# A change to a kernel

A Trainium2 kernel in raw Bass. Each change is traced through the code before it is run; then its result is given, and at the end why.

## The inputs

From the reference program:

~~~python
kernel_name = 'mk_vit_tower_d2_tok_img1024_r4_d17c4e'
~~~

The reference program's inputs, by name, type and shape:

~~~text
x: float32 [16, 3, 96, 96]
L0_tok_W: float32 [256, 768]
L0_tok_b: float32 [256]
L0_tok_cls_token: float32 [1, 1, 256]
L0_tok_pos_embed: float32 [1, 37, 256]
L0_attn_W_kv: float32 [256, 64]
L0_attn_g_kv: float32 [64]
L0_attn_W_kdec: float32 [64, 256]
L0_attn_W_vdec: float32 [64, 256]
L0_attn_W_q: float32 [256, 128]
L0_attn_W_qdec: float32 [128, 256]
L0_attn_W_krope: float32 [256, 512]
L0_attn_W_qrope: float32 [128, 512]
L0_attn_W_o: float32 [256, 256]
L0_ffn_shared_up: float32 [1, 256, 1024]
L0_ffn_shared_down: float32 [1, 1024, 256]
L0_ffn_routed_up: float32 [8, 256, 1024]
L0_ffn_routed_down: float32 [8, 1024, 256]
L0_ffn_router_w: float32 [256, 8]
L1_attn_w_in: float32 [256, 256]
L1_attn_w_x: float32 [256, 96]
L1_attn_w_dt: float32 [64, 256]
L1_attn_b_dt: float32 [256]
L1_attn_A_log: float32 [256, 16]
L1_attn_Dp: float32 [256]
L1_ffn_gate_weight: float32 [64, 256]
L1_ffn_e_bias: float32 [64]
L1_ffn_w1: float32 [64, 128, 256]
L1_ffn_w2: float32 [64, 256, 128]
L1_ffn_w3: float32 [64, 128, 256]
L1_ffn_shared_gate: float32 [256, 256]
L1_ffn_shared_up: float32 [256, 256]
L1_ffn_shared_down: float32 [256, 256]
~~~

## The kernel

This version passes the check below. Parts that the changes do not touch are left out, as marked.

~~~python
from contextlib import ExitStack
import numpy as np
import concourse.bass as bass
from concourse import mybir
F32 = mybir.dt.float32
BF16 = mybir.dt.bfloat16
ALU = mybir.AluOpType
ACT = mybir.ActivationFunctionType
AX = mybir.AxisListType
P = 128
B = 16
T = 37
NT = B * T
# ... lines 14 to 21 left out
NH, HD, RD = 16, 16, 32
R_KV, R_Q = 64, 128
SCALE = float(HD + RD) ** -0.5
IMGS = 3
GR = IMGS * T
GROUPS = [(g * GR, min(GR, NT - g * GR)) for g in range(-(-NT // GR))]
NG = len(GROUPS)
MASKED = -1e30
PROBS = 4
SCR_ROPE = 16 * NT + NG * NH * 32 + 2 * NT + 2 * NT + 4 * P
# ... lines 32 to 73 left out
def vit_tower(nc, A, out):
    ctx = ExitStack()
    with ctx:
        def sb(name, shape, dt=F32):
            return ctx.enter_context(nc.sbuf_tensor(name, shape, dt))
        def sem(name):
            return ctx.enter_context(nc.semaphore(name))
        PS = ctx.enter_context(nc.psum_tensor("PS", [P, 8, 512], F32))
# ... lines 82 to 89 left out
        ident = sb("ident", [P, P])
# ... lines 91 to 93 left out
        maskb = sb("maskb", [GR, 4, GR], BF16)
        before = sb("before", [P, 8, 8])
# ... lines 96 to 138 left out
        cls_rows = scratch[:, NTILE * D:2 * NTILE * D].rearrange("p (t d) -> p t d", t=NTILE)
        (qk, vpad, OT, kvn, qc, wkac, rt) = views(
            (P, (2, 4, 2, NT)), (GR, (NG, NH, 32)), (P, (2, NT)), (R_KV, (NT,)), (P, (NT,)), (R_KV, (4, P)),
            (P, (2, 4, NT)))
        rope_at = SCR_ROPE
        prob = scratch[0:GR, rope_at:rope_at + PROBS * 8 * GR].rearrange("p (b h n) -> p b h n", b=PROBS, h=8)
        probT = scratch[0:GR, rope_at + PROBS * 8 * GR:rope_at + (PROBS + 4) * 8 * GR].rearrange("p (b h n) -> p b h n", b=4, h=8)
        assert rope_at + (PROBS + 4) * 8 * GR <= SCR
        rt_c = w0dn[:, 0:2, :, :].rearrange("p s f d -> p (s f d)")[:, 0:4 * NT].rearrange("p (j n) -> p j n", j=4)
        wkar = w0flat[:, 0:1024].rearrange("p (c m n) -> p c m n", c=2, m=4)
        wkbr = w0flat[:, 1024:1536].rearrange("p (c m n) -> p c m n", c=2, m=2)
        wqa = w0flat[:, 1536:2048].rearrange("p (m n) -> p m n", m=4)
        wqb = w0flat[:, 2048:2304].rearrange("p (m n) -> p m n", m=2)
        ropeq = w0flat[:, 2304:2304 + 6 * T].rearrange("p (j t) -> p j t", j=6)
        kvrow = w0flat[:, 2560:2560 + NTILE * R_KV].rearrange("p (t r) -> p t r", t=NTILE)
        kvsq = w0flat[:, 2880:2880 + NTILE * R_KV].rearrange("p (t r) -> p t r", t=NTILE)
        ssq = sb("ssq", [P, NTILE])
        rms = sb("rms", [P, NTILE])
# ... lines 157 to 162 stand in the diff
        by_expert = nc.dram_tensor("by_expert", (NIT0, 2, HS, D), F32, kind="Internal").ap()
        rows_by_expert = by_expert.rearrange("i j p d -> (i j p) d")
        zeros = sb("zeros", [P, D])
        chosen0b = sb("chosen0b", [P, NTILE, 8], BF16)
        nitems = sb("nitems", [P, 8])
        in_reach = sb("in_reach", [P, SLOTS0, NTILE, K0])
        slot_in = sb("slot_in", [P, SLOTS0, NTILE])
        oh0 = sb("oh0", [P, SLOTS0, NTILE, TS], BF16)
        found0 = sb("found0", [HS, SLOTS0, 2])
        idx0 = sb("idx0", [HS, SLOTS0, 2], mybir.dt.uint32)
        xrow = nc.dram_tensor("xrow", (NT, D), F32, kind="Internal").ap()
        sized = sb("sized", [P, 2, 8])
        nitems2 = sb("nitems2", [P, 2, 8])
        upto_items = sb("upto_items", [P, 2, 8])
        first_slot = sb("first_slot", [P, 2, 8])
        first_row = sb("first_row", [P, 2, 8])
        ones16 = sb("ones16", [P, 16])
        slot_of = sb("slot_of", [P, NTILE, 8])
# ... lines 181 to 210 left out
        zerosb = sb("zerosb", [P, 512], BF16)
        w1s = sb("w1s", [P, SLOTS1, W1C])
        (silu_g, hT1, posm1, xe1, xeT1, ysp, hTs, sgs, acc_sb) = views(
            (P, (2, FIRST)), (P, (SLOTS1, NT)), (P, (NTILE, NR1 + 1)), (P, (2, 2, XGW)), (P, (2, 2 * MC)), (P, (2, D)),
            (P, (2, MC)), (P, (2, MC)), (P, (2, NTILE, D)))
        wsp = w0dn[:, :, :, :].rearrange("p s f d -> p (s f d)")[:, 0:GROUP * W1C].rearrange("p (q w) -> p q w", q=GROUP)
        oh = sb("oh", [P, 2, NTILE, MC], BF16)
        iota1 = sb("iota1", [P, TS])
        negslot = sb("negslot", [P, 1])
        tokens = sb("tokens", [P, NTILE + 1, 3], BF16)
        found = sb("found", [P, 2])
        idx_nxt = sb("idx_nxt", [P, 2], mybir.dt.uint32)
        idx_cur = sb("idx_cur", [P, 2, 2], mybir.dt.uint32)
        gate_cur = sb("gate_cur", [P, 2])
        xg = nc.dram_tensor("xg", (XROWS, XGW), F32, kind="Internal").ap()
        acc = [nc.dram_tensor(f"acc{q}", (XROWS, D), F32, kind="Internal").ap() for q in range(2)]
        scores = sb("scores", [P, NTILE, NR1])
        sfc = sb("sfc", [P, NTILE, NR1])
        top8g = sb("top8g", [P, NTILE * NGRP, 8])
        gscore = sb("gscore", [P, NTILE, NGRP])
        tmp = sb("tmp", [P, NTILE, NR1])
        top8 = sb("top8", [P, NTILE, 8])
        chosen = sb("chosen", [P, NTILE, NR1])
        chosenb = sb("chosenb", [P, NTILE, NR1], BF16)
        gates1 = sb("gates1", [P, NTILE, NR1 + 2])
        validb = sb("validb", [P, NTILE], BF16)
        early_b = sb("early_b", [P, NTILE, 3], BF16)
        upto = sb("upto", [NR1, NR1])
        place = sb("place", [NR1, NS1])
        numbers = sb("numbers", [NR1, 3])
        kept = sb("kept", [NR1, 1])
        dense = sb("dense", [NR1, 3])
        active = sb("active", [NR1, 4])
        rank_n = sb("rank_n", [NR1, 4])
        onehot = sb("onehot", [NR1, NLIST])
        sums_f = sb("sums_f", [1, 6])
        loops_f = sb("loops_f", [1, 4])
        counts = sb("counts", [1, 2])
        lists = sb("lists", [1, LM_AT + 1], mybir.dt.int32)
        patch_in = [sem(f"patch_in{k}") for k in range(KP)]
        pos_in = sem("pos_in")
        attn_in = sem("attn_in")
        attn2_in = sem("attn2_in")
        route_in = sem("route_in")
        scan_in = sem("scan_in")
        embed_mm = sem("embed_mm")
        dve_step = sem("dve_step")
        act_step = sem("act_step")
        var_ready = sem("var_ready")
        std_ready = sem("std_ready")
        shift_ready, xn_ready, xn_act = sem("shift_ready"), sem("xn_ready"), sem("xn_act")
        xT_mm = sem("xT_mm")
        xT_lo = sem("xT_lo")
        xT_hi = sem("xT_hi")
        sq_rms_ready, rrms_qc_ready, kvrow_kvn_ready = (
            sem(n) for n in ("sq_rms_ready", "rrms_qc_ready", "kvrow_kvn_ready"))
        kvq_mm = sem("kvq_mm")
        rope_mm, rope_read, rope_done = sem("rope_mm"), sem("rope_read"), sem("rope_done")
# ... lines 269 to 275 stand in the diff
        route0_mm, route0_step, r0_exp = sem("route0_mm"), sem("route0_step"), sem("r0_exp")
        up_in = [sem(f"up_in{s}") for s in range(SLOTS0 + 1)]
        dn_in = [sem(f"dn_in{s}") for s in range(SLOTS0 + 1)]
        dve_zeroed = sem("dve_zeroed")
        tail_ready = sem("tail_ready")
        items_ready, slots_ready, sorted_out = sem("items_ready"), sem("slots_ready"), sem("sorted_out")
        xe_in = [sem(f"xe_in{s}") for s in range(SLOTS0)]
        y_out = [sem(f"y_out{s}") for s in range(SLOTS0)]
        yg_in = [[sem(f"yg_in{k}_{t}") for t in range(NTILE)] for k in range(K0)]
        pool_passed = sem("pool_passed")
        xeT_mm, xeT_ready = sem("xeT_mm"), sem("xeT_ready")
        yT_ready, yback_mm = sem("yT_ready"), sem("yback_mm")
        up_mm, gelu_done, y_mm, y_taken = sem("up_mm"), sem("gelu_done"), sem("y_mm"), sem("y_taken")
        late_mm = sem("late_mm")
        u_mm = sem("u_mm")
        dtw_mm, dtw_ready = sem("dtw_mm"), sem("dtw_ready")
        bc_mm, b_c_ready = sem("bc_mm"), sem("b_c_ready")
        inp_part, inp_rest = sem("inp_part"), sem("inp_rest")
        rows_out, cb_in = sem("rows_out"), [sem(f"cb_in{q}") for q in range(2)]
# ... lines 295 to 326 left out
        YT_PARTS = ((0, 3 * P), (3 * P, NT - 3 * P))
# ... lines 328 to 370 left out
        def _(sp):
# ... lines 372 to 376 left out
            sp.dma_start(ident[:, :], A["ident"]).then_inc(pos_in, 16)
# ... lines 378 to 400 left out
            for s, (a, b) in ((0, (0, part)), (1, (part, part + 3 * P)), (1, (part + 3 * P, 2 * part))):
                sp.dma_start(rows_by_expert[a:b].rearrange("(p r) d -> p r d", p=P),
                             zeros[:, :].unsqueeze(1).broadcast_to([P, (b - a) // P, D])).then_inc(y_out[s], 16)
# ... lines 404 to 435 left out
            sp.dma_start(xg[NT:XROWS, :].rearrange("(p r) d -> p (r d)", r=2).rearrange("p (q w) -> p q w", w=2 * XGW // 4),
                         zeros[0:(XROWS - NT) // 2, 0:2 * XGW // 4].unsqueeze(1).broadcast_to(
# ... lines 438 to 441 left out
            sp.dma_start(cb[:, 0:2, :], rows_c[0:2, :].unsqueeze(0).broadcast_to([P, 2, NT])).then_inc(cb_in[0], 16)
            for n in range(2, NS):
# ... lines 444 to 447 left out
                sp.dma_start(cb[:, n % CROWS, :], rows_c[n].unsqueeze(0).broadcast_to([P, NT])).then_inc(cb_in[n % 2], 16)
# ... lines 449 to 476 left out
                    if items:
                        for q in range(2):
                            load_sparse(i, 2 * s + q)
                    load_down(e, x, s)
            with sp.Fori(0, short) as i:
                load_experts(i, lambda i, s: i * 2 + (HE + s), True)
            with sp.Fori(short, wide) as i:
                load_experts(i, lambda i, s: (i - short) * 2 + (FE + 2 + s), True)
            with sp.Fori(wide, both) as i:
                load_experts(i, lambda i, s: (i - wide) * 2 + (ME + s), True)
            load_experts(both, lambda i, s: mids * 2 + (ME + s), False)
            for q in range(2):
                sp.wait_ge(acc_done[q], both * 32 + 16 * ZEROED)
                sp.dma_start(acc_sb[:, q, 0:4, :], acc[q][0:4 * P, :].rearrange("(p t) d -> p t d", t=4)).then_inc(acc_in[q], 16)
                sp.dma_start(acc_sb[0:ROWS[4], q, 4, :], acc[q][4 * P:NT, :]).then_inc(acc_in[q], 16)
            for t in (4, 0, 2):
                store_rows(sp, t, both)
            sp.wait_ge(out_done, 16 * NTILE)
# ... lines 495 to 500 stand in the diff
            return rt_c if k % 3 == 2 else rt[:, k % 3]
        @block.gpsimd
        def _(pool):
            nc.gpsimd.memset(vpad[:, :, :, :], 0.0).then_inc(pool_zeroed, 1)
            nc.gpsimd.memset(zeros[:, :], 0.0).then_inc(pool_zeroed, 1)
            for k in range(7):
                u, odd = divmod(k, 2)
                m, r = 2 * (u // 2) + odd, rope_buffer(k)
# ... lines 509 to 521 stand in the diff
                for j in range(2):
                    nc.gpsimd.indirect_dma_start(
                        xe[:, s, j * D:(j + 1) * D], None, xrow,
                        bass.IndirectOffsetOnAxis(ap=idx0[:, s, j:j + 1], axis=0)).then_inc(xe_in[s], 16)
            for s in range(SLOTS0):
                pool.wait_ge(y_out[s], ROWS_ZEROED[s])
            pool.wait_ge(items_ready, 2)
            iters0 = pool.value_load(items[0:1, ITERS_AT:ITERS_AT + 1], min_val=2, max_val=PAIRS0 + 1)
            pool.wait_ge(tail_ready, 1)
            before_last = [pool.value_load(items[0:1, BEFORE_LAST + s:BEFORE_LAST + s + 1], min_val=0,
                                           max_val=PAIRS0) for s in range(SLOTS0)]
            pool.wait_ge(xe_in[0], 32)
            pool.wait_ge(up_in[0], 16)
            for t in range(NTILE):
                for k in range(K0):
                    nc.gpsimd.indirect_dma_start(
                        rows_by_expert, bass.IndirectOffsetOnAxis(ap=slots[0:ROWS[t], k, t:t + 1], axis=0),
                        xn[0:ROWS[t], t, :], None).then_inc(sorted_out, 16)
            pool.wait_ge(sorted_out, 16 * NTILE * K0)
# ... lines 541 to 562 left out
            for q in range(2):
                for z in range(ZEROED):
                    pool.dma_start(acc[q][3 * P * z:3 * P * (z + 1), :].rearrange("(p r) d -> p r d", r=3),
                                   zeros[:, :].unsqueeze(1).broadcast_to([P, 3, D])).then_inc(acc_done[q], 16)
# ... lines 567 to 613 left out
        def _(act):
            steps = [0]
            def link(ins):
                steps[0] += 1
                ins.then_inc(act_step, 1)
                act.wait_ge(act_step, steps[0])
            def layernorm(l):
# ... lines 621 to 630 left out
                nc.scalar.copy(xT[:, 1, a * P:b * P], PS[:, XT_BANK[l] + 1, 0:(b - a) * P]).then_inc(xT_hi, 1)
            layernorm(0)
            for t in range(NTILE):
                act.wait_ge(kvq_mm, t + 1)
                nc.scalar.activation(kvsq[:, t, :], PS[:, KV_BANK[t], 0:R_KV], ACT.Square,
                                     accum_out=ssq[:, t:t + 1]).then_inc(sq_rms_ready, 1)
# ... lines 637 to 639 left out
            for t in range(NTILE):
                nc.scalar.activation(kvrow[:, t, :], PS[:, KV_BANK[t], 0:R_KV], ACT.Copy,
                                     scale=rrms[:, t:t + 1]).then_inc(kvrow_kvn_ready, 1)
            act.wait_ge(kvq_mm, NTILE + 2)
            nc.scalar.activation(kvn, PS[0:R_KV, 4:6, :].rearrange("p b n -> p (b n)")[:, 0:NT], ACT.Copy,
                                 scale=g_kv[:, 0:1]).then_inc(kvrow_kvn_ready, 1)
            act.wait_ge(pool_zeroed, 1)
            def v_of(i, g0, n, rows):
                src = PS[0:rows, V_BANK[i], (g0 % 2) * D:(g0 % 2 + n) * D].rearrange("p (g q r j d) -> p r (g q) j d", g=n, q=2, r=2, j=4)
                dst = vpad[0:rows, g0:g0 + n].rearrange("p g (q r j) c -> p r (g q) j c", q=2, r=2, j=4)
                for r in range(2):
                    last = nc.scalar.copy(dst[:, r, :, :, HD * r:HD * (r + 1)], src[:, r])
                return last
            def keep_v(i):
                act.wait_ge(v_mm, i + 1)
                if i < NG // 2 - 1:
                    v_of(i, 2 * i, 2, GR).then_inc(v_ready, 1)
                else:
                    v_of(i, 2 * i, 1, GR)
                    v_of(i, 2 * i + 1, 1, GROUPS[-1][1]).then_inc(v_ready, 1)
            keep_v(0)
            def exps_of_heads(g):
# ... lines 662 to 668 stand in the diff
                        last = nc.scalar.activation(prob[0:rows, (2 * g) % PROBS, i, 0:rows],
                                                    PS[0:rows, score_bank(g, j), (i % 4) * GR:(i % 4) * GR + rows], ACT.Exp,
                                                    bias=mx[0:rows, i:i + 1],
                                                    accum_out=rsum[0:rows, g % 2, i:i + 1])
                    last.then_inc(exp_ready, 1)
            def exps(u):
                rows = GROUPS[u // 2][1]
                p = prob[0:rows, u % PROBS, :, 0:rows]
                act.wait_ge(s_shift, u // 2 + 1)
                nc.scalar.activation(p, p, ACT.Exp).then_inc(exp_ready, 1)
            def keep_transposed(u, qs=(0, 1)):
                g, x = divmod(u, 2)
                rows = GROUPS[g][1]
                if g >= 2:
                    act.wait_ge(pv_mm, g - 1)
                for q in qs:
                    k = 2 * u + q
                    act.wait_ge(pt_mm, k + 1)
                    nc.scalar.copy(probT[0:rows, u % 4, 4 * q:4 * q + 4, 0:rows],
                                   PS[0:rows, 4 + k % 2, 0:4 * GR].rearrange("p (c n) -> p c n", c=4)[:, :, 0:rows]).then_inc(pt_ready[q], 1)
# ... lines 689 to 696 stand in the diff
                    keep_v(1)
                    keep_v(2)
                if g:
                    keep_transposed(2 * g - 1, (0,))
                exps(2 * g + 1)
                if g >= 2:
                    keep_output(g - 2)
                if g == NG - 1:
                    nc.scalar.activation(rms[:, :], ssq[:, :], ACT.Sqrt, bias=RMS_EPS, scale=1.0 / R_KV)
                keep_transposed(2 * g)
            keep_output(NG - 2)
            keep_transposed(2 * NG - 1, (0,))
            keep_output(NG - 1)
            layernorm(1)
            act.wait_ge(route0_step, 1)
            nc.scalar.activation(lg0[:, :, :], lg0[:, :, :], ACT.Exp).then_inc(r0_exp, 1)
            act.wait_ge(dtw_mm, 2)
            act.wait_ge(dve_zeroed, 2)
            nc.scalar.copy(dtlow_w[:, :], PS[0:R_DT, 5, 0:D]).then_inc(dtw_ready, 1)
            for w in range(2):
                last = nc.scalar.copy(bc_w[:, :, 32 * w:32 * w + NS],
# ... lines 718 to 738 left out
            nc.scalar.copy(dt_w[:, :, :].rearrange("p k n -> p (k n)"), PS[:, 5, :]).then_inc(dtw_ready, 1)
# ... lines 740 to 755 left out
            for n in range(NS):
                for c in range(2):
# ... lines 758 to 765 left out
                    if k == 0:
                        act.wait_ge(bc_mm, 1)
                        for m in range(2):
                            nc.scalar.copy(bT[32 * m:32 * m + NS, 0:HALF], PS[64 * m:64 * m + NS, 4 + m, 0:HALF]).then_inc(b_c_ready, 1)
                if n == 0:
                    for m in range(2):
                        nc.scalar.copy(cT[:, half(m)], PS[64 * m + 32:64 * m + 32 + NS, 4 + m, 0:HALF]).then_inc(b_c_ready, 1)
                    act.wait_ge(inp_ready, 2)
                    nc.scalar.copy(inp3[0:NS, :], inpT).then_inc(inp_part, 1)
                if n == 1:
                    act.wait_ge(inp_rest, 1)
                    nc.scalar.copy(inp3[32:32 + NS, :], rest[32:32 + NS, :]).then_inc(inp_part, 1)
                if n == 2:
                    act.wait_ge(inp_rest, 2)
                    nc.scalar.copy(inp3[64:64 + NS, :], rest[64:64 + NS, :]).then_inc(inp_part, 1)
            nc.scalar.activation(rms[:, :], ssq[:, :], ACT.Sqrt, bias=RMS_EPS, scale=1.0 / R_KV)
            act.wait_ge(yT_mm, PATCHED + 1)
            for p, (c0, width) in enumerate(YT_PARTS):
                nc.scalar.copy(du[:, 0, c0:c0 + width], PS[:, 4 + p, 0:width]).then_inc(lower_kept, 1)
            act.wait_ge(yT_mm, PATCHED + 2)
            nc.scalar.copy(du[:, 1, 0:YT_PARTS[0][1]], PS[:, 6, 0:YT_PARTS[0][1]]).then_inc(upper_kept[0], 1)
            layernorm(3)
            nc.scalar.activation(rms[:, :], ssq[:, :], ACT.Sigmoid)
            for p, (a, b) in enumerate(ROUTER_PARTS):
                n, rows = ((2, P), (1, ROWS[4]))[p]
                act.wait_ge(xn_ready, 3 * 3 + 2 + p)
                nc.scalar.copy(h[0:rows, 4 * p:4 * p + n, :].rearrange("p t d -> p (t d)"),
# ... lines 793 to 796 left out
            def silu_part(x, part, bank, n, c0, width):
                act.wait_ge(gu_mm, x * 2 + n)
                return nc.scalar.activation(silu_g[:, part, 0:width], PS[:, bank, 0:width], ACT.Silu)
            def silu_of(x, halves=(0, 1), parts=PARTS1):
                for n in halves:
                    c0, width = parts[n]
                    silu_part(x, n, 2 * n, n + 1, c0, width).then_inc(silu_ready, 1)
            def silu_of_first(x, s):
                silu_part(x, s, 2 * s, 2, 0, FIRST).then_inc(silu_ready, 2)
            def keep_items(hh, q):
                act.wait_ge(t_mm, hh * 2 + (q + 1))
                nc.scalar.copy(xeT1[:, q, :], PS[:, 6 + q, 0:2 * MC]).then_inc(xeT1_ready, 1)
# ... lines 809 to 846 left out
        def _(dve):
# ... lines 848 to 853 left out
            def link(ins):
                step(ins)
                settle()
            def layernorm(l, last_tile, first_of_last=None):
# ... lines 858 to 865 left out
                link(nc.vector.reciprocal(rstd[:, a:b], std[:, a:b]))
# ... lines 867 to 876 left out
                def normalize_last():
                    dve.wait_ge(std_ready, 2 * l + 2)
                    link(nc.vector.reciprocal(rstd[:, b:NTILE], std[:, b:NTILE]))
# ... lines 880 to 892 left out
            def rank_of(score):
                sj = score.unsqueeze(2).broadcast_to([P, NTILE, 8, 8])
                se = score.unsqueeze(3).broadcast_to([P, NTILE, 8, 8])
                step(nc.vector.tensor_tensor(cmp_gt[:, :, :, :], sj, se, ALU.is_gt))
                link(nc.vector.tensor_tensor(cmp_eq[:, :, :, :], sj, se, ALU.is_equal))
                link(nc.vector.tensor_tensor(cmp_eq[:, :, :, :].rearrange("p t e j -> p t (e j)"),
                                             cmp_eq[:, :, :, :].rearrange("p t e j -> p t (e j)"),
                                             before[:, :, :].rearrange("p e j -> p (e j)").unsqueeze(1).broadcast_to([P, NTILE, 64]),
                                             ALU.mult))
                link(nc.vector.tensor_tensor(cmp_gt[:, :, :, :], cmp_gt[:, :, :, :], cmp_eq[:, :, :, :], ALU.add))
                link(nc.vector.tensor_reduce(rank[:, :, :], cmp_gt[:, :, :, :], AX.X, ALU.add))
# ... lines 904 to 921 left out
            step(nc.vector.memset(rsum[:, :, :], 0.0))
            dve.wait_ge(sq_rms_ready, NTILE + 1)
            settle()
            nc.vector.reciprocal(rrms[:, :], rms[:, :]).then_inc(rrms_qc_ready, 1)
# ... lines 926 to 929 left out
            def rope_product(k, j, bank, tab):
                return nc.vector.tensor_tensor(
                    rope_buffer(k)[:, j, :].rearrange("p (n b t) -> p n b t", n=2, t=T),
                    PS[:, bank:bank + 2, 0:HALF].rearrange("p n (b t) -> p n b t", t=T),
                    (ropet if k % 4 >= 2 else ropeq)[:, tab, :].unsqueeze(1).unsqueeze(1).broadcast_to([P, 2, 8, T]), ALU.mult)
# ... lines 935 to 943 left out
                                dve.wait_ge(rope_done, k - 2)
                            rope_product(k, 1, bank, 2 + odd)
                            last = rope_product(k, 2, bank, 4 + odd)
                    else:
                        odd = part - 1
                        rope_product(2 * unit + odd, 0, bank, odd)
                        last = rope_product(2 * unit + odd, 3, bank, 2 + odd)
                    last.then_inc(rope_read, 1)
            dve.wait_ge(rope_read, 12)
            r = rope_buffer(7)
            nc.vector.tensor_tensor(qk[:, 1, 3, 0, :], r[:, 0, :], r[:, 1, :], ALU.subtract)
            nc.vector.tensor_tensor(qk[:, 1, 3, 1, :], r[:, 2, :], r[:, 3, :], ALU.add).then_inc(rope_add, 1)
            def scores_in(g, a, b):
                rows = GROUPS[g][1]
                return PS[0:rows, a:b, 0:4 * GR].rearrange("p j (m n) -> p j m n", m=4)[:, :, :, 0:rows]
            def shift_scores(g):
                rows = GROUPS[g][1]
                u = 2 * g + 1
                dve.wait_ge(s_mm, g + 1)
                for j in range(2):
                    bank = score_bank(g, j)
                    nc.vector.tensor_reduce(mx[0:rows, 4 * j:4 * j + 4], scores_in(g, bank, bank + 1)[:, 0], AX.X, ALU.max,
                                            negate=True).then_inc(max_ready, 1)
                m8 = mx[0:rows, 8:16].rearrange("p (j m) -> p j m", j=2)
                link(nc.vector.tensor_reduce(m8, scores_in(g, 2, 4), AX.X, ALU.max, negate=True))
                if u >= PROBS:
# ... lines 970 to 985 stand in the diff
                                        ALU.add).then_inc(h_attn, 1)
                dve.wait_ge(h_attn, t + 1)
                step(nc.vector.bn_stats(stats[:, t, :], h[:, t, :]))
            def keep_transposed(u):
                g, x = divmod(u, 2)
                rows = GROUPS[g][1]
                if g >= 2:
                    dve.wait_ge(pv_mm, g - 1)
                dve.wait_ge(pt_mm, 2 * u + 2)
                nc.vector.tensor_copy(probT[0:rows, u % 4, 4:8, 0:rows],
                                      PS[0:rows, 5, 0:4 * GR].rearrange("p (c n) -> p c n", c=4)[:, :, 0:rows]).then_inc(pt_ready[1], 1)
            for g in range(NG):
# ... lines 998 to 1008 stand in the diff
            dve.wait_ge(route0_mm, 1)
            logits = PS[:, 7, 0:NTILE * 8].rearrange("p (t e) -> p t e", t=NTILE)
            def over_e(v, n=8):
                return v[:, :].unsqueeze(2).broadcast_to([P, NTILE, n])
            link(nc.vector.tensor_reduce(r5[:, :], logits, AX.X, ALU.max))
            nc.vector.tensor_tensor(lg0[:, :, :], logits, over_e(r5), ALU.subtract).then_inc(route0_step, 1)
            dve.wait_ge(r0_exp, 1)
            link(nc.vector.tensor_reduce(r5[:, :], lg0[:, :, :], AX.X, ALU.add))
            link(nc.vector.reciprocal(r5[:, :], r5[:, :]))
            link(nc.vector.tensor_tensor(p0[:, :, :], lg0[:, :, :], over_e(r5), ALU.mult))
            dve.wait_ge(route_in, 11 * 16)
            rank_of(p0[:, :, :])
            nc.vector.scalar_tensor_tensor(chosen0b[:, :, :], rank[:, :, :], float(K0), over_e(validb), ALU.is_lt,
                                           ALU.mult).then_inc(route0_step, 1)
            for tiles in EARLY:
                a, b = tiles[0], tiles[-1] + 1
                nc.vector.tensor_tensor(h[:, a:b, :], h[:, a:b, :], xn[:, a:b, :], ALU.add).then_inc(y_taken, 1)
            step(nc.vector.tensor_tensor(h[:, LATE[0]:NTILE, :], h[:, LATE[0]:NTILE, :], xn[:, LATE[0]:NTILE, :], ALU.add))
# ... lines 1027 to 1035 left out
            link(nc.vector.tensor_tensor(nitems2[:, :, :], sized[:, :, :],
                                         nitems[:, :].unsqueeze(1).broadcast_to([P, 2, 8]), ALU.mult))
# ... lines 1038 to 1041 left out
            step(nc.vector.tensor_tensor(place2[:, :, :],
                                         place[0:1, 0:ITEMS0].rearrange("p (i s) -> p s i", s=SLOTS0)[:, 0:1, :].broadcast_to([1, 2, PAIRS0]),
                                         upto_items[0:1, :, 7:8].broadcast_to([1, 2, PAIRS0]), ALU.is_le))
            link(nc.vector.tensor_scalar(first_row[:, :, :], first_slot[:, :, :], float(TS), 1.0, ALU.mult, ALU.add))
            step(nc.vector.tensor_reduce(counts[:, 0:2], place2[:, :, :], AX.X, ALU.add))
            link(nc.vector.tensor_tensor(first_row[:, :, :], first_row[:, :, :], sized[:, :, :], ALU.mult))
            link(nc.vector.tensor_tensor(first_row[:, 0, :], first_row[:, 0, :], first_row[:, 1, :], ALU.add))
            link(nc.vector.tensor_tensor(slot_of[:, :, :], earlier0,
                                         first_row[:, 0:1, :].broadcast_to([P, NTILE, 8]), ALU.add))
# ... lines 1051 to 1060 left out
            link(nc.vector.tensor_reduce(slot_in[:, :, :], in_reach[:, :, :, :], AX.X, ALU.add))
# ... lines 1062 to 1064 left out
            def match_slots(s):
                nc.vector.tensor_tensor(oh0[:, s, :, :], iota1[:, :].unsqueeze(1).broadcast_to([P, NTILE, TS]),
                                        slot_in[:, s, :].unsqueeze(2).broadcast_to([P, NTILE, TS]),
                                        ALU.is_equal).then_inc(route0_step, 1)
            def rows_of_slots(s):
                dve.wait_ge(route0_mm, 3 + s)
                link(nc.vector.tensor_reduce(found0[:, s, :], PS[0:HS, 7, 128 + 4 * s:132 + 4 * s].rearrange("p (j c) -> p j c", j=2),
                                             AX.X, ALU.add))
                nc.vector.tensor_scalar(idx0[:, s, :], found0[:, s, :], float(NT - 1), None, ALU.min).then_inc(slots_ready, 1)
            match_slots(0)
            step(nc.vector.tensor_tensor(item_cmp[:, 0:SLOTS0, :], flat_upto[0:1, :].unsqueeze(1).broadcast_to([1, SLOTS0, 16]),
                                         place[0:1, 0:SLOTS0].unsqueeze(2).broadcast_to([1, SLOTS0, 16]), ALU.is_lt))
            settle()
            link(nc.vector.tensor_reduce(item_e[:, 0:SLOTS0], item_cmp[:, 0:SLOTS0, :], AX.X, ALU.add))
# ... lines 1079 to 1085 left out
            link(nc.vector.tensor_tensor(item_cmp[:, :, :], flat_upto[0:1, :].unsqueeze(1).broadcast_to([1, NIT0, 16]),
                                         place[0:1, 0:NIT0].unsqueeze(2).broadcast_to([1, NIT0, 16]), ALU.is_lt))
            step(nc.vector.tensor_scalar(big_f[:, :], counts[:, 0:1], 1.0, None, ALU.max))
            link(nc.vector.tensor_reduce(item_e[:, :], item_cmp[:, :, :], AX.X, ALU.add))
# ... lines 1090 to 1097 left out
            link(nc.vector.tensor_reduce(counts[:, 0:1], last_first[:, :], AX.X, ALU.max))
            link(nc.vector.tensor_scalar(cmp_items[:, :, :], place[0:1, 0:ITEMS0].rearrange("p (i s) -> p s i", s=SLOTS0),
                                         counts[:, 0:1], None, ALU.is_le))
            link(nc.vector.tensor_reduce(before_last_f[:, :], cmp_items[:, :, :], AX.X, ALU.add))
            nc.vector.tensor_copy(items[:, BEFORE_LAST:BEFORE_LAST + SLOTS0], before_last_f[:, :]).then_inc(tail_ready, 1)
            for k in range(K0):
                link(nc.vector.tensor_tensor(rank[:, :, :], slot_of[:, :, :],
                                             slots8[:, :, k:k + 1].broadcast_to([P, NTILE, 8]), ALU.is_equal))
                link(nc.vector.tensor_tensor(rank[:, :, :], rank[:, :, :], p0[:, :, :], ALU.mult))
                link(nc.vector.tensor_reduce(gate_k[:, k, :], rank[:, :, :], AX.X, ALU.add))
# ... lines 1108 to 1227 left out
            for x in (slice(c0, c0 + width) for c0, width in YT_PARTS):
                nc.vector.tensor_tensor(hc[:, 3 + (NS - 1) % 3, x], hs[:, (NS - 1) % STATES, 1, x], cb[:, (NS - 1) % CROWS, x],
                                        ALU.mult).then_inc(hc_ready, 1)
            c0, width = YT_PARTS[1]
            dve.wait_ge(yT_mm, PATCHED + 3)
            nc.vector.tensor_copy(du[:, 1, c0:c0 + width], PS[:, 7, 0:width]).then_inc(upper_kept[1], 1)
# ... lines 1234 to 1244 left out
            def hidden(x, slot, halves=(0, 1), parts=PARTS1):
                for n in halves:
                    c0, width = parts[n]
                    dve.wait_ge(silu_ready, x * 2 + (n + 1))
                    nc.vector.tensor_tensor(hT1[:, slot, c0:c0 + width], silu_g[:, n, 0:width], PS[:, 2 * n + 1, 0:width],
# ... lines 1250 to 1269 left out
            for p, (a, b) in enumerate(ROUTER_PARTS):
                dve.wait_ge(sig_ready, p + 1)
                link(nc.vector.tensor_tensor(sfc[:, a:b, :], scores[:, a:b, :],
                                             e_bias[:, :].unsqueeze(1).broadcast_to([P, b - a, NR1]), ALU.add))
                for t in range(a, b):
                    for g in range(NGRP):
                        step(nc.vector.max(top8g[:, t * NGRP + g, :], sfc[:, t, 8 * g:8 * g + 8]))
# ... lines 1277 to 1288 left out
            link(nc.vector.tensor_tensor(tmp[:, :, :].rearrange("p t (g e) -> p (t g) e", g=NGRP),
                                         sfc[:, :, :].rearrange("p t (g e) -> p (t g) e", g=NGRP),
                                         gscore[:, :, :].rearrange("p t g -> p (t g)").unsqueeze(2).broadcast_to([P, NTILE * NGRP, 8]),
                                         ALU.mult))
            for t in range(NTILE):
                step(nc.vector.max(top8[:, t, :], tmp[:, t, :]))
            settle()
            for t in range(NTILE):
                step(nc.vector.match_replace(tmp[:, t, :], top8[:, t, :], tmp[:, t, :], REMOVED))
            settle()
            nc.vector.tensor_scalar(chosenb[:, :, :], tmp[:, :, :], REMOVED, None, ALU.is_equal).then_inc(choice_ready, 1)
# ... lines 1300 to 1328 left out
            for k, n in enumerate((NDS // 2, NDM // 2, NDF // 2, NS1 // GROUP)):
                step(nc.vector.tensor_reduce(sums_f[:, k:k + 1], PS[0:1, 7, at:at + n], AX.X, ALU.add))
# ... lines 1331 to 1344 left out
            link(nc.vector.scalar_tensor_tensor(scores[:, :, :], tmp[:, :, :], REMOVED, scores[:, :, :], ALU.is_equal, ALU.mult))
            link(nc.vector.tensor_reduce(r5[:, :], scores[:, :, :], AX.X, ALU.add))
            link(nc.vector.tensor_scalar(r5[:, :], r5[:, :], 1e-20, None, ALU.add))
            link(nc.vector.reciprocal(r5[:, :], r5[:, :]))
# ... lines 1349 to 1356 left out
            step(nc.vector.scalar_tensor_tensor(chosen[:, :, :], tmp[:, :, :], REMOVED, over_e(validb, NR1), ALU.is_equal, ALU.mult))
# ... lines 1358 to 1365 left out
            def match_items(at, hh):
                for q in range(2):
# ... lines 1368 to 1370 left out
                    nc.vector.tensor_tensor(
                        oh[:, q, :, :], iota1[:, 0:MC].unsqueeze(1).broadcast_to([P, NTILE, MC]),
                        posm1[:, :, bass.ds(col, 1)].broadcast_to([P, NTILE, MC]), ALU.is_equal).then_inc(oh_ready, 1)
            def rows_of_items(n, bank=5):
                dve.wait_ge(l_mm, n)
                got = PS[:, bank, 0:6].rearrange("p (q c) -> p q c", q=2)
                nc.vector.tensor_reduce(found[:, :], got[:, :, 0:2], AX.X, ALU.add).then_inc(row_steps, 1)
# ... lines 1378 to 1463 left out
        def _(pe):
# ... lines 1465 to 1468 left out
            def transpose_xn(l, tiles, fill=0):
                for t in tiles:
                    xn_landed(pe, l, t)
                    for c in range(2):
                        bank, at = (XT_BANK[l] + c, t) if t < NTILE - 1 else (XT_BANK[l] + 2, c)
                        last = nc.tensor.transpose(PS[:, bank, at * P:(at + 1) * P],
                                                   xn[:, t, c * P:(c + 1) * P], ident[:, :])
# ... lines 1476 to 1509 left out
            for t in range(NTILE):
                pe.wait_ge(kvrow_kvn_ready, t + 1)
                last = nc.tensor.transpose(PS[0:R_KV, 4 + t // 4, (t % 4) * P:(t % 4 + 1) * P], kvrow[:, t, :], ident[:, :])
# ... lines 1513 to 1534 left out
            def scores_start(g, quads=(0, 1, 2, 3)):
                rows = GROUPS[g][1]
                for j in quads:
                    mm(PS[0:rows, score_bank(g, j), 0:4 * GR].rearrange("p (m n) -> p m n", m=4)[:, :, 0:rows], identb[0:rows, 0:rows],
                       maskb[0:rows, :, 0:rows], start=True, stop=False)
            def scores_of(g, m):
                c0, rows = GROUPS[g]
                for ab in range(2):
                    for j in range(4):
                        r = slice(32 * j, 32 * j + 32)
                        last = mm(PS[0:rows, score_bank(g, j), m * GR:m * GR + rows], qk[r, 0, m, ab, c0:c0 + rows], qk[r, 1, m, ab, c0:c0 + rows],
                                  start=False, stop=m == 3 and ab == 1)
                return last
            def next_scores(g):
# ... lines 1549 to 1551 left out
                pe.wait_ge(exp_ready, 3 * g - 2)
# ... lines 1553 to 1555 left out
                if not other:
                    pe.wait_ge(exp_ready, 3 * g - 1)
# ... lines 1558 to 1562 left out
            scores_start(0)
            for m in range(2):
                pe.wait_ge(rope_done, 3 + m)
                scores_of(0, m)
            def make_v(i):
                for g in (2 * i, 2 * i + 1):
                    c0, rows = GROUPS[g]
                    last = mm(PS[0:rows, V_BANK[i], (g % 2) * D:(g % 2 + 1) * D], kvn[:, c0:c0 + rows], wvdec[:, :],
                              start=True, stop=True)
                last.then_inc(v_mm, 1)
            pe.wait_ge(rope_read, 11)
            make_v(0)
            pe.wait_ge(rope_done, 7)
            scores_of(0, 2)
            pe.wait_ge(rope_add, 1)
            scores_of(0, 3).then_inc(s_mm, 1)
            make_v(1)
            pe.wait_ge(rope_read, 12)
# ... lines 1581 to 1587 stand in the diff
                        pe.wait_ge(pt_ready[q], u)
                    for y in range(4):
                        last = nc.tensor.transpose(PS[0:rows, 4 + k % 2, y * GR:y * GR + rows], prob[0:rows, u % PROBS, 4 * q + y, 0:rows],
                                                   ident[0:rows, 0:rows])
                    last.then_inc(pt_mm, 1)
            def times_v(g):
# ... lines 1594 to 1599 stand in the diff
                    for j in range(4):
                        last = mm(PS[32 * j:32 * j + 32, 7, (m // 2) * GR:(m // 2) * GR + rows], vpad[0:rows, g, 4 * m + j, :],
                                  probT[0:rows, (2 * g + j // 2) % 4, 4 * (j % 2) + m, 0:rows], start=m % 2 == 0, stop=m % 2 == 1)
                last.then_inc(pv_mm, 1)
            def project_out(t):
                pe.wait_ge(o_ready, t + 2)
                if t < 3:
                    if t:
                        pe.wait_ge(h_attn, t)
                else:
                    pe.wait_ge(exp_ready, 3 * NG - 1)
                for m in range(2):
                    last = mm(PS[0:ROWS[t], WO_BANK[t], 0:D], OT[:, m, t * P:t * P + ROWS[t]], wo[:, m, :], start=m == 0, stop=m == 1)
                last.then_inc(wo_mm, 1)
            def scan_low_weights():
                for e in range(2):
                    last = mm(PS[0:R_DT, 5, 0:D], w_x[:, e, 0:R_DT], w_inT[:, e, :], start=e == 0, stop=e == 1)
                last.then_inc(dtw_mm, 1)
# ... lines 1618 to 1629 left out
            for g in range(NG):
                if g + 1 < NG:
# ... lines 1632 to 1645 left out
            times_v(NG - 1)
# ... lines 1647 to 1688 left out
            def transpose_item(s, width):
                for j, n in enumerate(PART[width]):
                    for c in range(2):
                        last = nc.tensor.transpose(PS[:, 7, c * TS + j * HS:c * TS + j * HS + n],
                                                   xe[0:n, s, j * D + c * P:j * D + (c + 1) * P], ident[0:n, 0:n])
# ... lines 1694 to 1711 left out
            def rows_back(i, s):
                pe.wait_ge(y_taken, i * SLOTS0 + (2 * NE + s))
                pe.wait_ge(yT_ready, i * (SLOTS0 * 2) + (2 * s + 2))
                for c in range(2):
                    for j, n in enumerate(PART[TS]):
                        last = nc.tensor.transpose(PS[0:n, 6, j * D + c * P:j * D + (c + 1) * P],
                                                   yT[:, c, j * HS:j * HS + n], ident[:, :])
# ... lines 1719 to 1795 left out
            def add_to_yT(src, c, parts=(0, 1), start=False):
                for p in parts:
                    c0, width = YT_PARTS[p]
                    last = mm(PS[:, 4 + 2 * c + p, 0:width], ident[:, :], src[:, c0:c0 + width], start=start, stop=True,
                              skip_group_check=True)
                return last
            def add_h(c):
                for p, tiles in enumerate(((0, 1, 2), (3, 4))):
                    for t in tiles:
                        at = t * P - YT_PARTS[p][0]
                        mm(PS[:, 4 + 2 * c + p, at:at + ROWS[t]], h[0:ROWS[t], t, c * P:(c + 1) * P], ident[0:ROWS[t], 0:ROWS[t]],
                           start=False, stop=True, skip_group_check=True)
            def y_rows(c, tiles):
                for t in tiles:
                    last = nc.tensor.transpose(PS[0:ROWS[t], t // 2, (t % 2) * D + c * P:(t % 2) * D + (c + 1) * P],
                                               du[:, c, t * P:t * P + ROWS[t]], ident[:, :])
# ... lines 1812 to 1874 left out
            def expert_up_part(s, n, j, bank=None, done=1, parts=PARTS1, steps=(0, 1)):
                c0, width = parts[n]
                for c in steps:
                    w = (2 * j + c) * F1
                    last = mm(PS[:, (2 * n if bank is None else bank) + j, 0:width], w1s[:, s, w:w + F1], xT[:, c, c0:c0 + width],
# ... lines 1880 to 1939 left out
            def transpose_rows(hh, s, q):
                pe.wait_ge(xe1_in[q], hh * 16 + 16)
                pe.wait_ge(ysp_ready, hh * 2 + (q + 1))
                for c in range(2):
                    last = nc.tensor.transpose(PS[:, 6 + q, c * MC:(c + 1) * MC], xe1[:, s, q, c * P:(c + 1) * P], ident[:, :])
# ... lines 1945 to 2031 left out
def shape_constants():
    bf = np.dtype("bfloat16")
    f = np.float32
    r = np.arange(GR)
# ... lines 2036 to 2050 left out
    before = np.broadcast_to(np.tril(np.ones((8, 8), f), -1), (P, 8, 8))
# ... lines 2052 to 2061 left out
    return dict(validb=valid.astype(bf), upto=np.triu(np.ones((NR1, NR1), f)),
                early_b=np.stack([valid, early, middle], 2).astype(bf),
                place=np.ascontiguousarray(np.broadcast_to(np.arange(1, NS1 + 1, dtype=f), (NR1, NS1))),
                iota1=np.ascontiguousarray(np.broadcast_to(np.arange(1, TS + 1, dtype=f), (P, TS))),
                negslot=-(NT + np.arange(MC, dtype=f)).reshape(P, 1), tokens=tokens.astype(bf),
                numbers=np.stack([e, e + 1, np.ones(NR1, f)], 1),
                ident=np.eye(P, dtype=f), identb=np.eye(P, dtype=f).astype(bf),
                onesb=np.ones((P, P), bf), upperb=np.triu(np.ones((P, P), f), 1).astype(bf),
                maskb=np.ascontiguousarray(np.broadcast_to(np.where(ok, 0.0, MASKED).astype(f)[:, None, :], (GR, 4, GR))).astype(bf),
# ... lines 2071 to 2074 left out
def head_quads(w, a, b, at):
    o = np.zeros((w.shape[0], 4, 4, 32), w.dtype)
    w4 = w.reshape(w.shape[0], 4, 4, w.shape[1] // NH)
# ... lines 2078 to 2084 left out
def kernel(**inputs):
# ... lines 2086 to 2100 left out
    a["wo"] = I["L0_attn_W_o"].reshape(2, 2, 4, HD, D).transpose(2, 1, 3, 0, 4).reshape(P, 2, D)
    a["wvdec"] = I["L0_attn_W_vdec"]
    a["wkac"] = head_quads(I["L0_attn_W_kdec"], 0, HD, 0)
# ... lines 2104 to 2107 left out
    a["wqa"] = head_quads(I["L0_attn_W_qdec"], 0, HD, 0) + head_quads(qr, 0, 16, 16)
# ... lines 2109 to 2122 left out
    a["e_bias"] = np.broadcast_to(I["L1_ffn_e_bias"], (P, NR1))
# ... lines 2124 to 2141 left out
~~~

## The check

Each version is built for the chip and then run in the instruction-level simulator with its race detector on. The run must end, and the outputs must be finite and agree with the reference within bounds. A version can fail by a data race, a semaphore race, a deadlock, NaN or inf, wrong values, a read of memory that it has not written, or a refusal by the build. The simulator fills memory that was never written with NaN and refuses most reads of bytes that still belong to an earlier tile.

## Change 1, to the kernel above

~~~diff
--- before.py
+++ after.py
@@ -157,6 +157,7 @@
         rrms = sb("rrms", [P, NTILE])
         mx = sb("mx", [GR, NH])
         rsum = sb("rsum", [GR, 2, NH])
+        rinv = sb("rinv", [GR, 2, NH])
         (hT0, xe, xeT, yT, ysb, yg, hTi) = views((P, (FT0, NT)), (HS, (SLOTS0, 2 * D)), (P, (SLOTS0, 2, TS)), (P, (2, TS)),
                                             (HS, (SLOTS0, 2 * D)), (P, (K0, NTILE, D)),
                                                  (P, (FT0, SLOTS0 * TS)))
@@ -269,7 +270,7 @@
         v_mm, v_ready, pool_zeroed = sem("v_mm"), sem("v_ready"), sem("pool_zeroed")
         s_mm, s_shift, max_ready = sem("s_mm"), sem("s_shift"), sem("max_ready")
         exp_ready, rope_add = sem("exp_ready"), sem("rope_add")
-        sums_ready, p_ready = sem("sums_ready"), sem("p_ready")
+        sums_ready, o_copied = sem("sums_ready"), sem("o_copied")
         pt_mm, pt_ready = sem("pt_mm"), [sem(f"pt_ready{q}") for q in range(2)]
         pv_mm, o_ready, wo_mm = sem("pv_mm"), sem("o_ready"), sem("wo_mm")
         h_attn = sem("h_attn")
@@ -495,6 +496,8 @@
         KV_BANK = (0, 6, 7, 5, 1)
         WO_BANK = (6, 6, 6, 0, 1)
         V_BANK = (4, 5, 7)
+        def parts_of_7(q, rows):
+            return PS[:, 7, q * GR:(q + 2) * GR].rearrange("p (m n) -> p m n", m=2)[:, :, 0:rows]
         def score_bank(g, j):
             return 6 if j == 1 and g in (1, 3) else j
         def rope_buffer(k):
@@ -509,13 +512,6 @@
                 pool.wait_ge(rope_read, 3 * u + 2 + odd)
                 nc.gpsimd.tensor_tensor(qk[:, u % 2, m, 0, :], r[:, 0, :], r[:, 1, :], ALU.subtract)
                 nc.gpsimd.tensor_tensor(qk[:, u % 2, m, 1, :], r[:, 2, :], r[:, 3, :], ALU.add).then_inc(rope_done, 1)
-            for u in range(2 * NG):
-                g, x = divmod(u, 2)
-                rows = GROUPS[g][1]
-                pool.wait_ge(sums_ready, u + 1)
-                nc.gpsimd.tensor_tensor(prob[0:rows, u % PROBS, :, 0:rows], prob[0:rows, u % PROBS, :, 0:rows],
-                                        rsum[0:rows, g % 2, 8 * x:8 * x + 8].unsqueeze(2).broadcast_to([rows, 8, rows]),
-                                        ALU.mult).then_inc(p_ready, 1)
             pool.wait_ge(xg_in, ROWS_IN)
             for s in range(SLOTS0):
                 pool.wait_ge(slots_ready, 2 + s)
@@ -662,7 +658,7 @@
                 rows = GROUPS[g][1]
                 if 2 * g >= PROBS:
                     act.wait_ge(pt_mm, 2 * (2 * g - PROBS) + 2)
-                    act.wait_ge(p_ready, 2 * (g - 2) + 1)
+                    act.wait_ge(sums_ready, g - 1)
                 for j in range(2):
                     act.wait_ge(max_ready, 2 * g + j + 1)
                     for i in range(4 * j, 4 * j + 4):
@@ -689,8 +685,7 @@
             def keep_output(g):
                 c0, rows = GROUPS[g]
                 act.wait_ge(pv_mm, g + 1)
-                nc.scalar.copy(OT[:, :, c0:c0 + rows],
-                               PS[:, 7, 0:2 * GR].rearrange("p (m n) -> p m n", m=2)[:, :, 0:rows]).then_inc(o_ready, 1)
+                nc.scalar.copy(OT[:, :, c0:c0 + rows], parts_of_7(0, rows)).then_inc(o_copied, 1)
             for g in range(NG):
                 exps_of_heads(g)
                 if g == 0:
@@ -970,16 +965,19 @@
                     dve.wait_ge(pt_mm, 2 * (u - PROBS) + 2)
                 nc.vector.tensor_tensor(prob[0:rows, u % PROBS, :, 0:rows].rearrange("p (j m) n -> p j m n", j=2), scores_in(g, 2, 4),
                                         m8.unsqueeze(3).broadcast_to([rows, 2, 4, rows]), ALU.add).then_inc(s_shift, 1)
-            def invert_sums(u):
-                g, x = divmod(u, 2)
+            def invert_sums(g):
                 rows = GROUPS[g][1]
-                rs = rsum[0:rows, g % 2, 8 * x:8 * x + 8]
-                dve.wait_ge(exp_ready, 3 * g + 2 + x)
-                if x:
-                    if g >= 2:
-                        dve.wait_ge(p_ready, u - 3)
-                    link(nc.vector.tensor_reduce(rs, prob[0:rows, u % PROBS, :, 0:rows], AX.X, ALU.add))
-                nc.vector.reciprocal(rs, rs).then_inc(sums_ready, 1)
+                dve.wait_ge(exp_ready, 3 * g + 3)
+                link(nc.vector.tensor_reduce(rsum[0:rows, g % 2, 8:16], prob[0:rows, (2 * g + 1) % PROBS, :, 0:rows],
+                                             AX.X, ALU.add))
+                if g >= 2:
+                    dve.wait_ge(pv_mm, g - 1)
+                nc.vector.reciprocal(rinv[0:rows, g % 2, :], rsum[0:rows, g % 2, :]).then_inc(sums_ready, 1)
+            def norm_output(g):
+                c0, rows = GROUPS[g]
+                dve.wait_ge(o_copied, g + 1)
+                nc.vector.tensor_tensor(OT[:, :, c0:c0 + rows], OT[:, :, c0:c0 + rows], parts_of_7(2, rows),
+                                        ALU.mult).then_inc(o_ready, 1)
             def add_attention(t):
                 dve.wait_ge(wo_mm, t + 1)
                 nc.vector.tensor_tensor(h[0:ROWS[t], t, :], PS[0:ROWS[t], WO_BANK[t], 0:D], h[0:ROWS[t], t, :],
@@ -998,11 +996,15 @@
                 shift_scores(g)
                 if g:
                     keep_transposed(2 * g - 1)
-                invert_sums(2 * g)
+                    invert_sums(g - 1)
+                if g >= 2:
+                    norm_output(g - 2)
                 if g >= 4:
                     add_attention(g - 4)
-                invert_sums(2 * g + 1)
             keep_transposed(2 * NG - 1)
+            invert_sums(NG - 1)
+            norm_output(NG - 2)
+            norm_output(NG - 1)
             for t in range(NG - 4, NTILE - 1):
                 add_attention(t)
             layernorm(1, lambda: add_attention(NTILE - 1))
@@ -1581,7 +1583,7 @@
             make_v(2)
             def transpose_p(u):
                 rows = GROUPS[u // 2][1]
-                pe.wait_ge(p_ready, u + 1)
+                pe.wait_ge(exp_ready, 3 * (u // 2) + 2 + u % 2)
                 for q in range(2):
                     k = 2 * u + q
                     if k >= 2:
@@ -1594,6 +1596,11 @@
                 rows = GROUPS[g][1]
                 if g:
                     pe.wait_ge(o_ready, g)
+                pe.wait_ge(sums_ready, g + 1)
+                for q in range(2):
+                    nc.tensor.transpose(PS[:, 7, (2 + q) * GR:(2 + q) * GR + rows],
+                                        rinv[0:rows, g % 2, :].rearrange("p (j q r) -> p q j r", j=4, q=2)[:, q].unsqueeze(3).broadcast_to([rows, 4, 2, HD]),
+                                        ident[0:rows, 0:rows])
                 for q in range(2):
                     pe.wait_ge(pt_ready[q], 2 * g + 2)
                 for m in range(4):
~~~

### Trace

1. The diff, in order.
 - Buffers: adds SBUF `rinv` [111, 2, 16] fp32.
 - Semaphores: `p_ready` goes, `o_copied` comes.
 - `parts_of_7(q, rows)`: a view of bank 7 from column q*GR.
 - Pool: the loop that multiplied `prob` by the inverted sums goes.
 - ACT `exps_of_heads`: the `p_ready` wait becomes `sums_ready >= g - 1`.
 - ACT `keep_output`: same copy, now increments `o_copied`.
 - DVE `invert_sums`: once per group, into `rinv`, one `sums_ready` each.
 - DVE `norm_output`: multiplies OT by bank 7 columns 222 to 443, increments `o_ready`.
 - DVE loop: `invert_sums(2 * g)` and `invert_sums(2 * g + 1)` leave iteration g; `invert_sums(g - 1)` and `norm_output(g - 2)` enter it.
 - PE `transpose_p`: waits on `exp_ready`.
 - PE `times_v`: waits on `sums_ready`, then makes two transposes of `rinv` into bank 7.

2. Constants. GR = 111, NT = 592, so NG = 6 with five groups of 111 and one of 37. `exps_of_heads` increments `exp_ready` once per j, and `exps` once, so there are three per group: 3g+1 after heads 0-3, 3g+2 after heads 4-7, 3g+3 after heads 8-15. `transpose_p(u)` waits 3*(u//2)+2+u%2, which is the right half for both parities.

3. Is the broadcast layout right? `times_v` puts head 4j+m at partitions 32j.., part m//2, and `v_of` places r = m%2 at HD*r. So partition 32j+16r+d of part q holds head 4j+2q+r. The view `"p (j q r) -> p q j r"` broadcast over HD gives exactly that order. `prob` has queries on partitions and the transposed `probT` has them on the free axis, so `rinv` transposed to [128, rows] lines up by query. Division after the product is algebraically the same. Values agree.

4. Are the new operands legal? The transpose reads SBUF and writes fp32 to PSUM, with 128 output partitions and at most 111 columns. It ends at column 444, inside the 512 of the bank. The broadcast input has three free dims; the Trainium skill does not say how the builder's transpose treats them. `norm_output` has one PSUM input, OT being SBUF, which meets the rule of one PSUM tensor input on VectorE. Nothing refused is visible.

5. Do the transposes disturb the sums in bank 7? They come before the group's matmuls. The later `start=m % 2 == 0` clears written bits, not data, as the Trainium skill's PSUM page states. The transposed columns survive, and part 0 is complete before m = 2 clears. This closes.

6. Bank 7 ordering. For g = 0 the transposes precede the `pt_ready` waits, and `make_v(2)` left V in bank 7 for ACT. `sums_ready >= 1` follows `invert_sums(0)`, which waits `exp_ready >= 3`, from `exps(1)`, which ACT issues after `keep_v(2)`; that queue is strict FIFO. For g >= 1, `pe.wait_ge(o_ready, g)` follows both the ACT copy (through `o_copied`) and the DVE read. This closes.

7. `rinv` and `rsum` reuse. `rinv[g % 2]` is rewritten after `pv_mm >= g - 1`, meaning `times_v(g - 2)` and its transposes ended. ACT writes `rsum[g % 2]` again after `sums_ready >= g - 1`, meaning `invert_sums(g - 2)` ended. The reduce is linked before the reciprocal. `prob` slots still have the `pt_mm` waits, and the reduce on an odd slot precedes the next shift on the same engine with a link. This closes.

8. Can it hang? `times_v(g)` needs `invert_sums(g)`, in DVE iteration g+1 just after `keep_transposed(2g+1)`, which `pt_ready[1] >= 2g+2` already needed. `invert_sums(g)` itself needs `exp_ready` 3g+3 and `pv_mm` g-1, both earlier. `norm_output(g - 2)` needs `o_copied` g-1, from ACT iteration g after `times_v(g - 2)`, whose needs lie in iteration g-1. `add_attention(g - 4)` needs `o_ready` g-2, also from iteration g-1. At the tail, `norm_output(4)` and `norm_output(5)` supply `o_ready` 5 and 6, the values for `project_out(3)` and `project_out(4)`. Lines 1632 to 1645 hold the PE order, but the new waits ask for no more score or `prob` transposes than the old ones. No cycle is visible.

9. What went with the removed waits? Old `invert_sums(2 * g)` made DVE wait `exp_ready >= 3g+2` inside iteration g, before `shift_scores(g + 1)`. That function writes `mx[0:rows, 4 * j:4 * j + 4]`, and `mx` is single-buffered. ACT reads it as `bias=mx[0:rows, i:i + 1]`. Does something still hold the write of group g+1 behind ACT's reads of group g?

10. Trip g = 0 to 1. DVE iteration 0 now is `shift_scores(0)` alone: the other calls need g >= 1. DVE then enters `shift_scores(1)`, whose wait before the reduces is `s_mm >= 2`. Its first reduce writes `mx[0:4]`, its second `mx[4:8]`. ACT reads `mx[4:8]` of group 0 in the j = 1 half of `exps_of_heads(0)`, which ends at `exp_ready` 2.

11. Does `s_mm >= 2` imply `exp_ready >= 2`? `next_scores(1)` waits `exp_ready` 3*1-2 = 1, which covers heads 0-3 and `mx[0:4]`. The wait for 3*1-1 = 2 stands under `if not other`. `score_bank(1, 1)` is 6 while `score_bank(0, 1)` is 1, so by the name the banks differ and that wait is skipped for g = 1. The definition of `other` and a few neighbouring lines are left out. The new `transpose_p(0)` wait of 2 helps only if PE issues it before the scores of group 1; the loop opens with `if g + 1 < NG`, which points to the scores first.

12. Other DVE waits cannot help: `keep_transposed(1)` and `invert_sums(0)` come after `shift_scores(1)`. The `u >= PROBS` wait is for u = 3, so it is not taken, and it stands after the writes. On the printed lines, DVE's write of `mx[4:8]` and ACT's bias reads of heads 4-7 have no order between them. Group 2, back in bank 1, has the same shape: iteration 1 of DVE waits only `exp_ready` 3, and `next_scores(2)` only 4, while 5 is needed.

13. Weighing. Layout, bank 7, `rinv`, `rsum` and the wait counts close. The lost `exp_ready` 3g+2 wait leaves `mx[4:8]` unprotected across the change of score bank, at group 1 first. A detector of unordered accesses should report it even if timing kept the values right. The reservation is the unprinted part of `next_scores`. The forecast is a data race on `mx` between VectorE and ScalarE.

Verdict before the run: it fails with a data race (chance of passing: 17 in 100).

### Result

The version was refused by the build.

~~~text
AssertionError: matmul: the stationary operand (lhsT) lowers to [[32, 111], [4, 4], [1, 2], [0, 16]], which must be a [K, M] pattern with exactly one free dimension (got 4 dims including the partition dim); slice or rearrange lhsT so its free dims merge (the compiler back end: "RHS AP can only have one free dimension")
  line 2146, in kernel: vit_tower(nc, aps, out)
  line 1465, in vit_tower: @block.tensor
  line 1646, in _: times_v(g - 1)
  line 1601, in times_v: nc.tensor.transpose(PS[:, 7, (2 + q) * GR:(2 + q) * GR + rows],
~~~

## Trying a fix

The build refuses the first transpose in `times_v`. `transpose` takes `rinv` as the stationary operand, and its view lowers to 111 partitions plus free dims j (step 4, count 4), r (step 1, count 2) and a stride-0 repeat of 16. They cannot merge into one free dim. Step 4 left this open; the new transposes set it off. A repair can store the 128 repeated columns before PE reads them. VectorE can expand while inverting, into 2 x 2 x 128 = 512 columns. The last 4*P scratch columns before `rope_at` held `wkac`, whose use ends before `s_mm` 1, so no new SBUF is needed. Separately, steps 9 to 12 show `mx[4:8]` unprotected; `shift_scores(g)` can wait for `exp_ready` 3g-1, the heads 4-7 reads of group g-1.

~~~diff
--- before.py
+++ after.py
@@ -158,5 +158,5 @@
         mx = sb("mx", [GR, NH])
         rsum = sb("rsum", [GR, 2, NH])
-        rinv = sb("rinv", [GR, 2, NH])
+        rinv = scratch[0:GR, rope_at - 4 * P:rope_at].rearrange("p (b q n) -> p b q n", b=2, q=2)
         (hT0, xe, xeT, yT, ysb, yg, hTi) = views((P, (FT0, NT)), (HS, (SLOTS0, 2 * D)), (P, (SLOTS0, 2, TS)), (P, (2, TS)),
                                             (HS, (SLOTS0, 2 * D)), (P, (K0, NTILE, D)),
@@ -955,4 +955,6 @@
                 rows = GROUPS[g][1]
                 u = 2 * g + 1
+                if g:
+                    dve.wait_ge(exp_ready, 3 * g - 1)
                 dve.wait_ge(s_mm, g + 1)
                 for j in range(2):
@@ -973,5 +975,9 @@
                 if g >= 2:
                     dve.wait_ge(pv_mm, g - 1)
-                nc.vector.reciprocal(rinv[0:rows, g % 2, :], rsum[0:rows, g % 2, :]).then_inc(sums_ready, 1)
+                for q in range(2):
+                    last = nc.vector.reciprocal(
+                        rinv[0:rows, g % 2, q, :].rearrange("p (j r d) -> p j r d", j=4, r=2),
+                        rsum[0:rows, g % 2, :].rearrange("p (j q r) -> p q j r", j=4, q=2)[:, q].unsqueeze(3).broadcast_to([rows, 4, 2, HD]))
+                last.then_inc(sums_ready, 1)
             def norm_output(g):
                 c0, rows = GROUPS[g]
@@ -1600,5 +1606,5 @@
                 for q in range(2):
                     nc.tensor.transpose(PS[:, 7, (2 + q) * GR:(2 + q) * GR + rows],
-                                        rinv[0:rows, g % 2, :].rearrange("p (j q r) -> p q j r", j=4, q=2)[:, q].unsqueeze(3).broadcast_to([rows, 4, 2, HD]),
+                                        rinv[0:rows, g % 2, q, :],
                                         ident[0:rows, 0:rows])
                 for q in range(2):
~~~

Each stationary operand is now 128 contiguous columns, in the same head order. The `pv_mm` wait still guards slot reuse, and the group g-1 exponentials never need `shift_scores(g)`, so the added wait should not hang. The risks are an unprinted user of the borrowed scratch columns, and an ordering that the removed `p_ready` waits supplied to left-out PE lines. Both look less likely than a pass. Chance of passing: 72 in 100.

The patched version passed the check.

The run confirms that the build accepts the 128-column operand and that the whole passes; the patched version was not run on a chip. It cures the refusal. No run tested the `mx` hunk alone. That `mx[4:8]` was unprotected also rests on left-out lines of `next_scores`, so the trace makes it probable and does not show it. The added wait also holds the `mx[0:4]` reduce, as the original wait in `invert_sums(2 * g)` did; on the printed lines, placed before the j = 1 reduce it would suffice. That `wkac` fills the borrowed columns and ends its use "before `s_mm` 1" rests partly on left-out lines.

## Why change 1 failed

The rule that decides comes from the build's message: a stationary operand may have exactly one free dimension, and the builder's transpose passes its data as that operand. Before the change no printed transpose took a broadcast. The inverted sums were broadcast only as an input of Pool's elementwise multiply of `prob`, and TensorE transposed `prob` one head at a time, a single contiguous run.

On a chip. The build refuses this version, so no program exists and nothing reaches a chip.

The trace in hindsight. Step 4 went wrong. It noted that "The broadcast input has three free dims", then ended "Nothing refused is visible".

The Trainium skill's TensorE page says that a transpose is a MATMUL with the data as one operand; the one-free-dim limit itself is in the message. Writing out the pattern would have shown dims that cannot merge, while printed older transposes, such as that of `kvrow[:, t, :]`, pass one free run.

Step 3's arithmetic holds for the values, and says nothing of whether the operand is legal.

Steps 9 to 12 named a possible second fault in the reuse of `mx[4:8]`. The build stopped first, so it was not run, and the data race that step 13 forecast is not how this version failed. The patched version waits for group g-1's heads 4-7 before it rewrites `mx`, so its pass does not show whether the race would have been reported.

To carry over. When a change feeds a rearranged or broadcast view to a TensorE transpose as its data, or to a matmul as its stationary operand, write out the [step, count] pairs and check that the free dims of the stationary operand merge into one.
